# A change to a kernel

A Trainium2 kernel in Tile for eight cores. Each change is traced through the code before it is run; then its result is given, and at the end why.

## The reference

~~~python
import numpy as np
import jax
import jax.numpy as jnp
def _softmax(x, axis=-1):
    return jax.nn.softmax(x, axis=axis)
def _gelu(x):
    return jax.nn.gelu(x, approximate=True)
def _silu(x):
    return jax.nn.silu(x)
def _sigmoid(x):
    return jax.nn.sigmoid(x)
def _layernorm(x, axis=-1, eps=1e-05):
    m = jnp.mean(x, axis=axis, keepdims=True)
    v = jnp.var(x, axis=axis, keepdims=True)
    return (x - m) / jnp.sqrt(v + eps)
def _scatter_add(tgt, idx, src, axis=0):
    return tgt.at[idx].add(src)
def _segment_sum(src, seg, n):
    return jax.ops.segment_sum(src, seg, n)
kernel_name = 'mk_adj_preln_d2_adj_r2_608ef7'
def setup_float32(seed: int=0):
    np.random.seed(seed)
    _w = jnp.asarray
    def _rec_inputs():
        import jax
        import jax.numpy as jnp
        _gk = jax.random.key(0)
        x = -0.0002928 + 1 * jax.random.normal(jax.random.fold_in(_gk, 1), (4096, 256), jnp.float32)
        _a = jax.random.bernoulli(jax.random.fold_in(_gk, 2), 0.000976562, (4096, 4096))
        _a = jnp.logical_or(_a, jnp.swapaxes(_a, -1, -2))
        _a = jnp.logical_or(_a, jnp.eye(4096, dtype=bool))
        _af = _a.astype(jnp.float32)
        adj = _af
        return (x, adj)
    x, adj = _rec_inputs()
    def _L0_gnn_setup():
        import jax, jax.numpy as jnp
        import numpy as np
        N = 4096
        D = 256
        L = 2
        NEG_SLOPE = 0.01
        def _gat_layer(x, W, adj):
            proj = x @ W
            Wh, Ws = jnp.split(proj, 2, axis=-1)
            scores = Wh @ Ws.T
            a = jax.nn.softmax(scores, axis=-1) * adj
            out = a @ Wh
            out = out + x
            return jax.nn.leaky_relu(out, NEG_SLOPE)
        key = jax.random.key(0)
        k1, k2, k3 = jax.random.split(key, 3)
        inputs = jax.random.normal(k1, (N, D), dtype=jnp.float32)
        adj = jax.random.randint(k2, (N, N), 0, 2).astype(jnp.float32)
        W_stack = jax.random.normal(k3, (L, D, 2 * D), dtype=jnp.float32) * (1.0 / np.sqrt(D))
        return {'inputs': inputs, 'adj': adj, 'W_stack': W_stack}
    _L0_gnn_all = _L0_gnn_setup()
    _L0_gnn_in = {k: v for k, v in _L0_gnn_all.items() if k in ('W_stack',)}
    del _L0_gnn_all
    def _L1_gnn_setup():
        import jax, jax.numpy as jnp
        import numpy as np
        N = 4096
        IN_C = 256
        OUT_C = 256
        key = jax.random.key(0)
        k1, k2, k3 = jax.random.split(key, 3)
        adj_matrix = jax.random.uniform(k1, (N, N), dtype=jnp.float32)
        x = jax.random.uniform(k2, (N, IN_C), dtype=jnp.float32)
        weight = jax.random.uniform(k3, (IN_C, OUT_C), dtype=jnp.float32) / 4 - 0.125
        return {'x': x, 'adj_matrix': adj_matrix, 'weight': weight}
    _L1_gnn_all = _L1_gnn_setup()
    _L1_gnn_in = {k: v for k, v in _L1_gnn_all.items() if k in ('weight',)}
    del _L1_gnn_all
    return {'x': x, 'adj': adj, 'L0_gnn_W_stack': _L0_gnn_in['W_stack'], 'L1_gnn_weight': _L1_gnn_in['weight']}
def reference_float32(x, adj, L0_gnn_W_stack, L1_gnn_weight):
    import jax
    import jax.numpy as jnp
    def _L0_gnn_ref(inputs, adj, W_stack):
        import jax, jax.numpy as jnp
        import numpy as np
        N = 4096
        D = 256
        L = 2
        NEG_SLOPE = 0.01
        def _gat_layer(x, W, adj):
            proj = x @ W
            Wh, Ws = jnp.split(proj, 2, axis=-1)
            scores = Wh @ Ws.T
            a = jax.nn.softmax(scores, axis=-1) * adj
            out = a @ Wh
            out = out + x
            return jax.nn.leaky_relu(out, NEG_SLOPE)
        x = inputs
        for l in range(W_stack.shape[0]):
            x = _gat_layer(x, W_stack[l], adj)
        return x
    def _L1_gnn_ref(x, adj_matrix, weight):
        import jax, jax.numpy as jnp
        import numpy as np
        N = 4096
        IN_C = 256
        OUT_C = 256
        n = adj_matrix.shape[0]
        deg = jnp.sum(adj_matrix, axis=1)
        dinv = (deg + 1.0) ** (-0.5)
        aug = dinv[:, None] * (adj_matrix + jnp.eye(n, dtype=adj_matrix.dtype)) * dinv[None, :]
        return jax.nn.relu(aug @ x @ weight)
    h = jnp.maximum(_layernorm(x, axis=-1), 0.0)
    x = x + _L0_gnn_ref(h, adj, L0_gnn_W_stack)
    h = jnp.maximum(_layernorm(x, axis=-1), 0.0)
    x = x + _L1_gnn_ref(h, adj, L1_gnn_weight)
    return x
_drawn_inputs = setup_float32
def setup_float32(seed=0):
    import zlib
    import numpy as np
    out = dict(_drawn_inputs(seed))
    spreads = {}
    factors = {'L0_gnn_W_stack': 3.848}
    for name, (base, spread) in spreads.items():
        noise = np.random.default_rng([zlib.crc32(name.encode()), seed]).standard_normal(out[name].shape)
        drawn = base * np.exp(spread * noise) if base else spread * noise
        out[name] = jnp.asarray(drawn.astype(out[name].dtype))
    for name, factor in factors.items():
        out[name] = (out[name] * factor).astype(out[name].dtype)
    return out
def setup_inputs():
    return {k: jnp.asarray(v).astype(jnp.bfloat16) for k, v in setup_float32(0).items()}
def reference(**inputs):
    out = reference_float32(**{k: v.astype(jnp.float32) for k, v in inputs.items()})
    return jax.tree.map(lambda v: v.astype(jnp.bfloat16), out)
~~~

## The kernel

This version passes the check below.

~~~python
from contextlib import ExitStack
import concourse.bass as bass
import concourse.tile as tile
from concourse import mybir
from concourse.libnrt import PhysicalAddress, get_dma_mask_from_physical, logical_to_physical_core_id
BF = mybir.dt.bfloat16
HF = mybir.dt.float16
F32 = mybir.dt.float32
U32 = mybir.dt.uint32
AF = mybir.ActivationFunctionType
ALU = mybir.AluOpType
AX = mybir.AxisListType
ET = mybir.EngineType
N, D, R, T = 4096, 256, 8, 4
P = 128
EPS = 1e-5
SLOPE = 0.01
def input_shard_spec():
    rows = (("core_a", "core_b", "hbm"), None)
    return {"x": rows, "adj": rows}
def kernel(tc, ins, outs):
    nc = tc.nc
    out = outs[0]
    with ExitStack() as es_:
        pool = lambda name, bufs: es_.enter_context(tc.sbuf_pool(name=name, bufs=bufs))
        pspool = lambda name, bufs: es_.enter_context(tc.psum_pool(name=name, bufs=bufs))
        const, keep, work, ework = pool("const", 1), pool("keep", 1), pool("work", 2), pool("ework", 3)
        adjp, small, snd_p, hTp = pool("adjp", 4), pool("small", 3), pool("snd_p", 4), pool("hTp", 4)
        ps_s, ps_t, ps_o = pspool("ps_s", 4), pspool("ps_t", 2), pspool("ps_o", 2)
        kh = [[keep.tile([P, R, D], HF, name=f"kh{l}_{c}") for c in range(T)] for l in range(2)]
        ks = [[keep.tile([P, R, D], HF, name=f"ks{l}_{c}") for c in range(T)] for l in range(2)]
        gg = [keep.tile([P, R, D], HF, name=f"gg{c}") for c in range(T)]
        og = [kh[0][c][:].bitcast(BF) for c in range(T)]
        cc = es_.enter_context(tc.collective(
            replica_groups=[list(range(R))], shared_outs=[a[:] for a in (*kh[0], *kh[1], *ks[0], *ks[1], *gg)], sems=24,
        ))
        es_.enter_context(tc.manual_schedule(engines={ET.PE, ET.DVE, ET.Activation, ET.Pool, ET.SP}))
        nc.scalar.preload_act_table_set("natural_log_exp_and_others")
        x0 = keep.tile([P, T, D], BF, name="x0")
        xv = ins["x"].rearrange("(q p e) d -> p q e d", p=P, e=2)
        nc.sync.dma_start(out=x0[:, 0, :], in_=xv[:, 0, 0, :])
        wst = [const.tile([P, 2, 512], BF, name=f"wst{l}") for l in range(2)]
        wv = ins["L0_gnn_W_stack"].rearrange("l (k p) e -> l p k e", p=P)
        nc.sync.dma_start(out=wst[0][:], in_=wv[0])
        nc.sync.dma_start(out=x0[:, 1, :], in_=xv[:, 0, 1, :])
        nc.sync.dma_start(out=x0[:, 2:T, :], in_=xv[:, 1, :, :])
        adj = [None] * T
        def rows_of(t):
            return ins["adj"].rearrange("(q p e) n -> q e p n", p=P, e=2)[t // 2, t % 2]
        def load_adj(t, q=None, h=None):
            q = q or nc.gpsimd
            if h != 1:
                adj[t] = adjp.tile([P, N], BF, name="adj")
            src = rows_of(t)
            if h is None:
                q.dma_start(out=adj[t][:], in_=src)
                return
            cut = lambda a: a.rearrange("p (r h f) -> p r h f", r=R, h=2)[:, :, h, :]
            q.dma_start(out=cut(adj[t][:]), in_=cut(src))
        load_adj(0, nc.sync)
        zw = nc.const_aps.tensor(1.0, [P, 512], BF)
        ident = const.tile([P, P], BF, name="ident")
        nc.gpsimd.memset(ident[:], 0.0)
        nc.gpsimd.affine_select(
            out=ident[:], in_=ident[:], compare_op=ALU.not_equal, fill=1.0, base=0,
            pattern=[[-1, P]], channel_multiplier=1,
        )
        identh = const.tile([P, P], HF, name="identh")
        nc.vector.tensor_copy(identh[:], ident[:])
        identf = const.tile([P, P], F32, name="identf")
        nc.vector.tensor_copy(identf[:], ident[:])
        eps_t = const.tile([P, 1], F32, name="eps_t")
        nc.vector.memset(eps_t[:], EPS)
        warm = ps_o.tile([P, 512], F32, name="o")
        def keep_warm(k, w=512):
            for _ in range(k):
                nc.tensor.matmul(warm[:, 0:w], zw[:, 0:P], zw[:, 0:w], start=True, stop=True)
        keep_warm(7)
        at = [[keep.tile([P, R // 2, P, 2], BF, name=f"at{t}_{c}")[:] for c in range(T)] for t in range(T)]
        pair = [gg[2 + q][:].bitcast(BF) for q in range(2)]
        resid = [[keep.tile([P, D], HF, name=f"res{t}") for t in range(T)]] * 2
        xr = [keep.tile([P, D], F32, name=f"xr{t}") for t in range(T)]
        qt = [[keep.tile([P, 2, P], HF, name=f"qt{t}") for t in range(T)]] * 2
        yown = [keep.tile([P, D], HF, name=f"yown{t}") for t in range(T)]
        fo = [y[:].bitcast(BF) for y in yown]
        dinv = keep.tile([P, T], F32, name="dinv")
        ldinv = keep.tile([P, T], F32, name="ldinv")
        deg = keep.tile([P, T], F32, name="deg")
        rdinv = keep.tile([P, T], F32, name="rdinv")
        def bcast(dst, src, sem):
            dst = dst if isinstance(dst, bass.AP) else dst[:]
            src = src if isinstance(src, bass.AP) else src[:]
            inc = cc.remote_dma_broadcast_einops(dst, src, remote_sem=cc.sems[sem], repeat="R p f -> S p R f")
            cc.wait_inc(cc.sems[sem], inc, acquire=[dst])
        def proj_a(l, t, early=0):
            tp = {0: ps_t, 1: ps_s, 2: ps_o}[early].tile([P, 2, P], HF, name=("tp", "s", "o")[early])
            for k in range(2):
                nc.tensor.transpose(tp[:, k, :], resid[l][t][:, k * P:(k + 1) * P], identh[:])
            hT = hTp.tile([P, 2, P], HF, name="hT")
            if l:
                nc.scalar.activation(out=hT[:], in_=tp[:], func=AF.Copy)
            else:
                nc.vector.tensor_copy(hT[:], tp[:])
            return hT
        def send_wh(l, t, snd):
            bcast(kh[l][t], snd[:, 0:D], 16 + l * T + t)
        def proj_b(l, t, hT, early=False):
            if early:
                pw, pj = (ps_s.tile([P, D], F32, name="s")[:] for _ in range(2))
            else:
                both = (ps_t if l else ps_o).tile([P, 512], F32, name="tp" if l else "o")
                pw, pj = both[:, D:], both[:, 0:D]
            snd = snd_p.tile([P, 512], HF, name="snd")
            for m in range(2):
                for k in range(2):
                    nc.tensor.matmul(
                        pw[:, m * P:(m + 1) * P], wst[l][:, k, D + m * P:D + (m + 1) * P], hT[:, k, :],
                        start=k == 0, stop=k == 1,
                    )
            if early:
                nc.scalar.activation(out=snd[:, D:], in_=pw, func=AF.Copy)
                bcast(ks[l][t], snd[:, D:], l * T + t)
            for k in range(2):
                nc.tensor.matmul(pj, hT[:, k, :], wst[l][:, k, 0:D], start=k == 0, stop=k == 1)
            if not early:
                nc.scalar.activation(out=snd[:, D:], in_=pw, func=AF.Copy)
                bcast(ks[l][t], snd[:, D:], l * T + t)
            nc.scalar.activation(out=snd[:, 0:D], in_=pj, func=AF.Copy)
            if not early:
                send_wh(l, t, snd)
            return snd
        def proj_c(l, t, snd):
            tq = ps_o.tile([P, 2, P], HF, name="o")
            for k in range(2):
                nc.tensor.transpose(tq[:, k, :], snd[:, k * P:(k + 1) * P], identh[:])
            nc.vector.tensor_copy(qt[l][t][:], tq[:])
        def adj_tr(t, c, dve=False):
            tp = ps_t.tile([P, R, P], BF, name="tp")
            for r in range(R):
                o = r * 512 + c // 2 * 256 + c % 2
                nc.tensor.transpose(tp[:, r, :], adj[t][:, o:o + 2 * P - 1:2], ident[:])
            if dve:
                nc.vector.tensor_copy(at[t][c].rearrange("p k i h -> p k h i"), tp[:].rearrange("p (k h) i -> p k h i", h=2))
            else:
                nc.scalar.activation(
                    out=at[t][c].rearrange("p k i h -> p k h i"), in_=tp[:].rearrange("p (k h) i -> p k h i", h=2), func=AF.Copy
                )
        mv = small.tile([P, T, 2], F32, name="mv0")
        lv = small.tile([P, T], F32, name="lv0")
        sc = small.tile([P, T], F32, name="sc0")
        cent = [work.tile([P, D], F32, name="f32p" if t % 2 else "f32w") for t in range(T)]
        def ln_bn(t):
            bst = small.tile([P, 6], F32, name="ln_st")
            nc.vector.bn_stats(out=bst[:], in_=x0[:, t, :])
            nc.vector.bn_aggr(out=mv[:, t, :], in_=bst[:])
        def ln_rstd(a, b):
            nc.scalar.activation(out=lv[:, a:b], in_=mv[:, a:b, 1], func=AF.Ln, bias=eps_t[:])
            nc.scalar.activation(out=sc[:, a:b], in_=lv[:, a:b], func=AF.Exp, scale=-0.5)
        def ln_cent(t):
            nc.vector.tensor_scalar(
                out=cent[t][:], in0=x0[:, t, :], scalar1=mv[:, t, 0:1], scalar2=0.0, op0=ALU.subtract, op1=ALU.max
            )
        def ln_mul(t):
            nc.vector.tensor_scalar(out=resid[0][t][:], in0=cent[t][:], scalar1=sc[:, t:t + 1], scalar2=None, op0=ALU.mult)
        snds = []
        ln_bn(0)
        ln_rstd(0, 1)
        ln_cent(0)
        ln_mul(0)
        keep_warm(2, P)
        ln_bn(1)
        ln_rstd(1, 2)
        hT = proj_a(0, 0, True)
        keep_warm(4, P)
        snds.append(proj_b(0, 0, hT, True))
        ln_cent(1)
        ln_bn(2)
        ln_mul(1)
        keep_warm(2, P)
        ln_rstd(2, 3)
        hT = proj_a(0, 1, True)
        ln_cent(2)
        ln_bn(3)
        ln_mul(2)
        keep_warm(2, P)
        snds.append(proj_b(0, 1, hT, True))
        ln_rstd(3, 4)
        send_wh(0, 0, snds[0])
        load_adj(1, h=0)
        send_wh(0, 1, snds[1])
        proj_c(0, 0, snds[0])
        da = [keep.tile([P, D], F32, name=f"da{t}") for t in range(T - 1)]
        djunk = const.tile([P, 16, 64], BF, name="djunk")
        degq = keep.tile([P, 2, 4], F32, name="degq")
        dspread = keep.tile([P, 2, 4, 32], HF, name="dspread")
        ones = const.tile([P, 1], HF, name="ones")
        nc.gpsimd.memset(ones[:], 1.0)
        fold = const.tile([P, 32], F32, name="fold")
        nc.vector.reduce_sum(fold[:], ident[:].rearrange("p (b j) -> p j b", j=32), axis=AX.X)
        def degree_pool(t, b):
            a = da[t]
            nc.gpsimd.tensor_tensor(
                out=a[:], in0=adj[t][:, 0:D] if b == 1 else a[:], in1=adj[t][:, b * D:(b + 1) * D], op=ALU.add
            )
        def load_blocks(t):
            adj[t] = adjp.tile([P, N], BF, name="adj")
            blk = adj[t][:].rearrange("p (k a j) -> p k a j", a=4, j=64)
            src = rows_of(t).rearrange("(a i) (k b j) -> a b i k j", a=4, b=4, j=64)
            nc.gpsimd.memset(blk[0:32, 0, 0, 0:2], 0.0)
            for b in range(4):
                for a in range(4):
                    nc.sync.dma_start(out=blk[b * 32:(b + 1) * 32, :, a, :], in_=src[a, b])
        def block_tr(t, q, h):
            rs = slice(h * 4, h * 4 + 4)
            blk = adj[t][:].bitcast(U32).rearrange("p (r q f) -> p q r f", r=R, q=2)
            nc.vector.transpose(pair[q][:, rs].bitcast(U32), blk[:, q, rs, :])
            if h:
                view = pair[q].rearrange("p r (i e) -> p r i e", e=2)
                for e in range(2):
                    nc.gpsimd.tensor_copy(
                        at[t][2 * q + e].rearrange("p k i h -> p k h i"),
                        view[:, :, :, e].rearrange("p (k h) i -> p k h i", h=2),
                    )
        def degree_q(t, a):
            src = adj[t][:].rearrange("p (k a j) -> p k a j", a=4, j=64)[:, :, a, :]
            nc.scalar.activation(out=djunk[:], in_=src, func=AF.Copy, accum_out=degq[:, t - 2, a:a + 1])
        def degree_sum(t):
            nc.scalar.activation(
                out=djunk[:, 0:4, :], in_=da[t][:].rearrange("p (a j) -> p a j", j=64), func=AF.Copy,
                accum_out=deg[:, t:t + 1],
            )
        def dinv_of(src, a, b):
            d1 = small.tile([P, T], F32, name="d1")
            nc.scalar.activation(out=d1[:, a:b], in_=src, func=AF.Ln, bias=1.0)
            nc.scalar.activation(out=dinv[:, a:b], in_=d1[:, a:b], func=AF.Exp, scale=-0.5)
            nc.scalar.activation(out=ldinv[:, a:b], in_=d1[:, a:b], func=AF.Copy, scale=-0.5)
            nc.scalar.activation(out=rdinv[:, a:b], in_=d1[:, a:b], func=AF.Exp, scale=0.5)
        def degree_spread():
            nc.vector.reduce_sum(degq[:, 0, :], da[2][:].rearrange("p (a j) -> p a j", a=4), axis=AX.X)
            for k in range(2):
                nc.vector.tensor_tensor(
                    out=dspread[:, k], in0=fold[:].unsqueeze(1).to_broadcast([P, 4, 32]),
                    in1=degq[:, k, :].unsqueeze(2).to_broadcast([P, 4, 32]), op=ALU.mult,
                )
        def degree_fin():
            pd = ps_o.tile([P, 2], F32, name="o")
            for k in range(2):
                nc.tensor.matmul(
                    pd[:, k:k + 1], dspread[:, k].rearrange("p a j -> p (a j)"), ones[:], start=True, stop=True
                )
            nc.vector.tensor_copy(deg[:, 2:T], pd[:])
            dinv_of(deg[:, 2:T], 2, T)
        order = ((0, 0), (0, 1), (1, 0), (1, 1), (0, 2), (1, 2), (0, 3), (2, 0), (1, 3), (2, 1), (2, 2), (2, 3))
        order2 = ((0, 0), (1, 0), (0, 1), (1, 1), (0, 2), (2, 0), (0, 3), (1, 2), (2, 1), (1, 3), (2, 2), (2, 3))
        items = [(l, *a) for l in range(2) for a in (*(order, order2)[l], *((3, c) for c in range(T)))]
        viadma = (17, 19, 21, 23, 25, 27)
        area = dict(i=0, j=0)
        scratch = {items[n]: nc.dram_tensor(f"scr{n}", (4, P, D), HF) for n in viadma}
        late = ((1, T - 1),)
        direct = ((0, T - 1), (1, T - 1))
        st = {}
        def s_stage(l, t, c, mid=None, pre=None):
            s = [ps_s.tile([P, 512], F32, name="s") for _ in range(2)]
            if (l, t) not in st:
                st[l, t] = dict(nm=small.tile([P, T], F32, name="nm"), ls=small.tile([P, 2 * T], F32, name="ls"), obs=[], n=0)
            d = st[l, t]
            i = d["n"]
            d["n"] += 1
            nm = d["nm"]
            hm = small.tile([P, 2], F32, name="hm")
            for h in range(2):
                for k in range(2):
                    nc.tensor.matmul(
                        s[h][:], qt[l][t][:, k, :],
                        ks[l][c][:, h::2, k * P:(k + 1) * P], start=k == 0, stop=k == 1,
                    )
                nc.vector.reduce_max(hm[:, h:h + 1], s[h][:], axis=AX.X, negate=True)
                if mid and h == 0:
                    mid()
            nc.vector.tensor_tensor(out=nm[:, i:i + 1], in0=hm[:, 0:1], in1=hm[:, 1:2], op=ALU.min)
            if pre:
                pre()
            e = ework.tile([P, R // 2, P, 2], HF, name="e")
            moved = (l, t, c) in scratch
            ev = e[:].rearrange("p k i h -> p (k i h)")
            for h in range(2):
                eo, ei = e[:, :, :, h], s[h][:].rearrange("p (k i) -> p k i", i=P)
                if moved:
                    eo = ev.rearrange("p (b k j h) -> p k b j h", b=4, k=4, h=2)[:, :, :, :, h]
                    ei = s[h][:].rearrange("p (k b j) -> p k b j", b=4, k=4)
                nc.scalar.activation(
                    out=eo, in_=ei, func=AF.Exp, bias=nm[:, i:i + 1], accum_out=d["ls"][:, h * T + i:h * T + i + 1]
                )
            if moved:
                scr = scratch[l, t, c]
                nc.sync.dma_start(out=scr.ap().rearrange("b p x -> p b x"), in_=ev.rearrange("p (b x) -> p b x", b=4))
                if "t" not in area:
                    area["t"] = adjp.tile([P, N], BF, name="adj")[:].bitcast(HF).rearrange("p (s x) -> p s x", s=4)
                blk = area["t"][:, area["i"] % 2]
                area["i"] += 1
                nc.sync.dma_start(out=blk, in_=scr.ap().rearrange("b (i a) x -> (b i) (a x)", a=4))
                return blk
            return e
        def t_tr(e):
            tp = ps_t.tile([P, R // 2, P, 2], HF, name="tp")
            for k in range(R // 2):
                nc.tensor.transpose(
                    tp[:, k].rearrange("p i h -> p (i h)").bitcast(F32),
                    e[:, k].rearrange("p i h -> p (i h)").bitcast(F32), identf[:],
                )
            return tp
        def t_blocks(n):
            tr = area["t"][:, 2 + area["j"] % 2]
            area["j"] += 1
            nc.vector.transpose(
                tr.bitcast(U32).rearrange("p (k i a) -> p k a i", k=4, a=4),
                es.pop(n).bitcast(U32).rearrange("p (a k j) -> p k a j", a=4, k=4),
            )
            pts[n] = t_mul(*items[n], tr.rearrange("p (k i h) -> p k i h", k=4, h=2))
        def t_mul(l, t, c, tp):
            pt = ework.tile([P, R // 2, P, 2], HF, name="pt")
            nc.vector.tensor_tensor(out=pt[:], in0=tp if isinstance(tp, bass.AP) else tp[:], in1=at[t][c], op=ALU.mult)
            return pt
        def o_stage(l, t, c, pt):
            o = ps_o.tile([P, D], F32, name="o")
            for r in range(R):
                nc.tensor.matmul(o[:], pt[:, r // 2, :, r % 2], kh[l][c][:, r, :], start=r == 0, stop=r == R - 1)
            obs = st[l, t]["obs"]
            if len(obs) < T - 1 or (l, t) not in direct:
                ob = work.tile([P, D], F32, name=f"ob{len(obs)}")
                i = len(obs)
                scaled = "wl" in st[l, t] and (l, t) not in late
                st[l, t].setdefault("scaled", set()).update([i] * scaled)
                nc.scalar.activation(
                    out=ob[:], in_=o[:], func=AF.Copy, scale=st[l, t]["wl"][:, i:i + 1] if scaled else 1.0
                )
                obs.append(ob)
                return None
            return o
        def weights_a(l, t):
            d = st[l, t]
            d["nmin"] = small.tile([P, 1], F32, name="nmin")
            nc.vector.tensor_reduce(out=d["nmin"][:], in_=d["nm"][:], axis=AX.X, op=ALU.min)
            d["w"] = small.tile([P, 2, T], F32, name="w")
            for h in range(2):
                nc.scalar.activation(out=d["w"][:, h, :], in_=d["nm"][:], func=AF.Exp, scale=-1.0, bias=d["nmin"][:])
        def weights_b(l, t):
            d = st[l, t]
            junk = small.tile([P, 2 * T], F32, name="junk")
            lt = small.tile([P, 1], F32, name="lt")
            nc.vector.scalar_tensor_tensor(
                out=junk[:], in0=d["w"][:].rearrange("p h c -> p (h c)"), scalar=1.0, in1=d["ls"][:],
                op0=ALU.mult, op1=ALU.mult, accum_out=lt[:],
            )
            rl = small.tile([P, 1], F32, name="rl")
            nc.vector.reciprocal(rl[:], lt[:])
            wl = small.tile([P, T], F32, name="wl")
            nc.vector.tensor_scalar(out=wl[:], in0=d["w"][:, 0, :], scalar1=rl[:], scalar2=None, op0=ALU.mult)
            d["wl"] = wl
            d["acc"] = resid[l][t]
        def partial(l, t, i):
            d = st[l, t]
            na = hTp.tile([P, D], F32, name="acc")
            if (l, t) in late:
                nc.vector.scalar_tensor_tensor(
                    out=na[:], in0=d["obs"][i][:], scalar=d["wl"][:, i:i + 1], in1=d["acc"][:], op0=ALU.mult, op1=ALU.add
                )
            else:
                ob = d["obs"][i]
                if i not in d["scaled"]:
                    nc.gpsimd.tensor_scalar(
                        out=ob[:], in0=ob[:], scalar1=d["wl"][:, i:i + 1], scalar2=0.0, op0=ALU.mult, op1=ALU.add
                    )
                nc.gpsimd.tensor_tensor(out=na[:], in0=ob[:], in1=d["acc"][:], op=ALU.add)
            d["acc"] = na
        def finish(l, t, o):
            d = st[l, t]
            if o is None:
                pre = d["acc"]
            else:
                pre = work.tile([P, D], F32, name="f32p")
                nc.vector.scalar_tensor_tensor(
                    out=pre[:], in0=o[:], scalar=d["wl"][:, T - 1:T], in1=d["acc"][:], op0=ALU.mult, op1=ALU.add
                )
            if l == 0:
                nc.vector.scalar_tensor_tensor(out=resid[1][t][:], in0=pre[:], scalar=SLOPE, in1=pre[:], op0=ALU.mult, op1=ALU.max)
            else:
                d["pre"] = pre
        def finish_x(t):
            pre = st[1, t]["pre"]
            xo = work.tile([P, D], F32, name="f32w")
            if t == T - 1:
                nc.vector.scalar_tensor_tensor(out=xo[:], in0=pre[:], scalar=SLOPE, in1=pre[:], op0=ALU.mult, op1=ALU.max)
                nc.vector.tensor_tensor(out=xr[t][:], in0=xo[:], in1=x0[:, t, :], op=ALU.add)
            else:
                nc.scalar.activation(out=xo[:], in_=pre[:], func=AF.Relu, scale=1.0 - SLOPE)
                nc.gpsimd.tensor_scalar(out=pre[:], in0=pre[:], scalar1=SLOPE, scalar2=0.0, op0=ALU.mult, op1=ALU.add)
                nc.gpsimd.tensor_tensor(out=pre[:], in0=pre[:], in1=x0[:, t, :], op=ALU.add)
                nc.gpsimd.tensor_tensor(out=xr[t][:], in0=xo[:], in1=pre[:], op=ALU.add)
        def finish_f(t):
            d = st[1, t]
            bst = small.tile([P, 6], F32, name="ln_st")
            nc.vector.bn_stats(out=bst[:], in_=xr[t][:])
            mv = small.tile([P, 2], F32, name="g_mv")
            nc.vector.bn_aggr(out=mv[:], in_=bst[:])
            lv = small.tile([P, 1], F32, name="g_lv")
            nc.scalar.activation(out=lv[:], in_=mv[:, 1:2], func=AF.Ln, bias=eps_t[:])
            sc = small.tile([P, 1], F32, name="g_sc")
            nc.scalar.activation(out=sc[:], in_=lv[:], func=AF.Exp, scale=-0.5, bias=ldinv[:, t:t + 1])
            cen = work.tile([P, D], F32, name="f32w")
            nc.vector.tensor_scalar(
                out=cen[:], in0=xr[t][:], scalar1=mv[:, 0:1], scalar2=0.0, op0=ALU.subtract, op1=ALU.max
            )
            d["g"] = (cen, sc)
        def finish_g(t):
            cen, sc = st[1, t]["g"]
            g = work.tile([P, D], HF, name="g")
            nc.scalar.activation(out=g[:], in_=cen[:], func=AF.Copy, scale=sc[:])
            return g
        def y_a(t, g):
            tp = (ps_t if t else ps_o).tile([P, 2, P], HF, name="tp" if t else "o")
            for k in range(2):
                nc.tensor.transpose(tp[:, k, :], g[:, k * P:(k + 1) * P], identh[:])
            gT = hTp.tile([P, 2, P], HF, name="hT")
            if t == 1:
                nc.scalar.activation(out=gT[:], in_=tp[:], func=AF.Copy)
            else:
                nc.vector.tensor_copy(gT[:], tp[:])
            return gT
        def y_b(t, gT):
            py = ps_t.tile([P, D], F32, name="tp")
            for k in range(2):
                nc.tensor.matmul(py[:], gT[:, k, :], wg[:, k, :], start=k == 0, stop=k == 1)
            nc.scalar.activation(out=yown[t][:], in_=py[:], func=AF.Copy)
            bcast(gg[t], yown[t], 8 + t)
        last_of = {(l, t): max(n for n, i in enumerate(items) if i[:2] == (l, t)) for l in range(2) for t in range(T)}
        zt = [None] * T
        def own_term(t):
            w = wide[:, t, :]
            nc.vector.scalar_tensor_tensor(
                out=w, in0=xr[t][:], scalar=rdinv[:, t:t + 1], in1=yown[t][:], op0=ALU.mult, op1=ALU.add
            )
            return w
        def own_split(t):
            w = own_term(t)
            parts = [work.tile([P, D], BF, name=f"half{k}") for k in range(2)]
            nc.vector.tensor_copy(parts[0][:], w)
            nc.vector.tensor_tensor(out=parts[1][:], in0=w, in1=parts[0][:], op=ALU.subtract)
            return parts
        def z_own(t, parts):
            for p in parts:
                nc.tensor.matmul(zt[t][:], ident[:], p[:], start=False, stop=False)
        done = {}
        def z_part(t, c, first=False):
            done[t] = done.get(t, 0) + 1
            for r in range(R):
                nc.tensor.matmul(
                    zt[t][:], at[t][c][:, r // 2, :, r % 2], gg[c][:, r, :], start=first and r == 0, stop=done[t] == T and r == R - 1
                )
        def z_fin(t, w=None):
            zx = zt[t]
            if w is not None:
                zx = work.tile([P, D], F32, name="f32p")
                nc.vector.tensor_tensor(out=zx[:], in0=zt[t][:], in1=w, op=ALU.add)
            nc.vector.scalar_tensor_tensor(
                out=fo[t], in0=zx[:], scalar=dinv[:, t:t + 1], in1=xr[t][:], op0=ALU.mult, op1=ALU.max
            )
        es, pts = {}, {}
        tps = {}
        def t_first(n):
            tps[n] = t_tr(es.pop(n))
        def t_last(n):
            pts[n] = t_mul(*items[n], tps.pop(n))
        def t_step(n):
            t_first(n)
            t_last(n)
        def between(n):
            if n == 1:
                adj_tr(1, 1)
            if n >= 2:
                if n not in viadma:
                    t_first(n)
                run_stages("a")
        NI = len(items)
        adj_tr(0, 0, True)
        adj_tr(0, 1)
        hT = proj_a(0, 2, 2)
        es[0] = s_stage(*items[0], mid=lambda: proj_c(0, 1, snds[1]), pre=lambda: snds.append(proj_b(0, 2, hT)))
        ln_cent(3)
        ln_mul(3)
        es[1] = s_stage(*items[1], pre=lambda: adj_tr(0, 2))
        hT = proj_a(0, 3, 2)
        t_step(0)
        aq = [None, None, None, (0, 3), (1, 2), (1, 3)]
        dq = [(t, b) for t in (0, 1, 2) for b in range(1, N // D)]
        stages = []
        def run_stages(only=""):
            ready = [a for a in stages if not only or a[0] == only]
            stages[:] = [a for a in stages if only and a[0] != only]
            for kind, t_, arg in ready:
                if kind[0] == "w":
                    stages.append((kind[1:], t_, arg))
                elif kind == "l":
                    l_, t_ = t_
                    finish(l_, t_, None)
                    if l_:
                        finish_x(t_)
                    stages.append((("wa", "wwwf" if t_ == 0 else "wwwz")[l_], t_, None))
                elif kind == "a":
                    stages.append(("wb" if only else "b", t_, proj_a(1, t_)))
                elif kind == "b":
                    stages.append(("wc", t_, proj_b(1, t_, arg)))
                elif kind == "c":
                    proj_c(1, t_, arg)
                elif kind == "z":
                    continue
                elif kind == "f":
                    stages.append(("g", t_, finish_f(t_)))
                elif kind == "g":
                    stages.append(("wwwya", t_, finish_g(t_)))
                elif kind == "ya":
                    stages.append(("yb", t_, y_a(t_, arg)))
                else:
                    y_b(t_, arg)
        ends = {last_of[k]: k for k in last_of}
        for n in range(NI - 2):
            lt_prev, lt_cur, lt_next = ends.get(n - 1), ends.get(n), ends.get(n + 1)
            run_stages()
            if lt_next:
                weights_a(*lt_next)
            if lt_cur:
                weights_b(*lt_cur)
                partial(*lt_cur, 0)
                partial(*lt_cur, 1)
            if n < 2:
                if n == 1:
                    t_step(1)
                    o_stage(*items[0], pts.pop(0))
                    adj_tr(1, 0, True)
            if n + 2 < NI:
                es[n + 2] = s_stage(*items[n + 2], pre=lambda: between(n))
            if n >= 2 and n not in viadma:
                t_last(n)
            run_stages()
            if n >= 2:
                o = o_stage(*items[n - 1], pts.pop(n - 1))
                if lt_cur:
                    partial(*lt_cur, T - 2)
                if o is not None:
                    finish(*lt_prev, o)
                    stages.append(("wa", lt_prev[1], None))
                elif lt_prev:
                    partial(*lt_prev, T - 1)
                    stages.append(("wl", lt_prev, None))
            if n in viadma:
                t_blocks(n)
            if n == 0:
                snds.append(proj_b(0, 3, hT))
            if n == 1:
                load_adj(1, h=1)
                load_blocks(2)
                nc.gpsimd.dma_start(out=wst[1][:], in_=wv[1])
                wg = const.tile([P, 2, D], BF, name="wg")
                nc.gpsimd.dma_start(out=wg[:], in_=ins["L1_gnn_weight"].rearrange("(k p) e -> p k e", p=P))
                load_blocks(3)
            if n in (2, 3):
                proj_c(0, n, snds[n])
            if 1 < n < len(aq) and aq[n]:
                adj_tr(*aq[n], n % 2 == 0)
            for _ in range(3 if n < 6 or n > 12 else 0):
                if dq and n >= 2:
                    degree_pool(*dq.pop(0))
            for b in ((0, 1), (2,), (3,), (4,), (5,), (6,), (7,))[n - 6] if 6 <= n < 13 else ():
                block_tr(2 + b // 4, b // 2 % 2, b % 2)
            if n in (14, 17, 19, 21):
                degree_q(3, (14, 17, 19, 21).index(n))
            if n in (18, 20):
                degree_sum((n - 18) // 2)
            if n == 25:
                degree_spread()
            if n == 26:
                degree_fin()
            if n == 22:
                dinv_of(deg[:, 0:2], 0, 2)
        l3 = (1, T - 1)
        weights_a(*l3)
        t_step(NI - 2)
        finish_f(1)
        o_stage(*items[NI - 3], pts.pop(NI - 3))
        t_step(NI - 1)
        g1 = finish_g(1)
        weights_b(*l3)
        partial(*l3, 0)
        partial(*l3, 1)
        o_stage(*items[NI - 2], pts.pop(NI - 2))
        partial(*l3, 2)
        gT1 = y_a(1, g1)
        o = o_stage(*items[NI - 1], pts.pop(NI - 1))
        finish(*l3, o)
        finish_x(3)
        y_b(1, gT1)
        zt[0] = ps_s.tile([P, D], F32, name="s")
        z_part(0, 0, True)
        finish_f(3)
        for t in (1, 2, 3):
            zt[t] = ps_s.tile([P, D], F32, name="s")
        z_part(1, 0, True)
        g3 = finish_g(3)
        finish_f(2)
        z_part(2, 0, True)
        z_part(3, 0, True)
        gT3 = y_a(3, g3)
        g2 = finish_g(2)
        z_part(0, 1)
        y_b(3, gT3)
        gT2 = y_a(2, g2)
        z_part(1, 1)
        y_b(2, gT2)
        z_part(2, 1)
        z_part(3, 1)
        wide = adjp.tile([P, N], BF, name="adj")[:].bitcast(F32).rearrange("p (k d) -> p k d", d=D)
        own = own_split(3)
        ow = [own_term(t) for t in range(3)]
        z_part(0, 3)
        z_part(0, 2)
        z_fin(0, ow[0])
        z_own(3, own)
        z_part(1, 2)
        z_part(1, 3)
        z_fin(1, ow[1])
        z_part(2, 2)
        z_part(2, 3)
        z_fin(2, ow[2])
        z_part(3, 2)
        z_part(3, 3)
        z_fin(3)
        ov = out.rearrange("(r q p e) d -> q e p r d", r=R, p=P, e=2)
        for arm in tc.SwitchCoreId([ET.Pool, ET.SP], n=128):
            me = arm.logical % R
            home = arm.logical - me
            phys = [logical_to_physical_core_id(home + r, arm.node_id_4) for r in range(R)]
            masks = [get_dma_mask_from_physical(p, phys[0]) for p in phys]
            to = PhysicalAddress.from_phys(phys[0])
            if me:
                for t in range(T):
                    cc.remote_dma(
                        og[t][:, me, :], fo[t], remote_sem=cc.sems[12 + t],
                        pid=to.pnc, routing_id=to.rid, dma_engine_mask=masks[me],
                    )
                continue
            for t in (0, 1, 2):
                nc.sync.dma_start(out=ov[t // 2, t % 2, :, 0, :], in_=fo[t])
                if t == 2:
                    nc.sync.dma_start(out=ov[1, 1, :, 0, :], in_=fo[3])
                for u in ((t,), (t,), (2, 3))[t]:
                    cc.wait_inc(cc.sems[12 + u], sum(m.bit_count() for m in masks[1:]), acquire=[og[u][:, 1:, :]])
                    nc.sync.dma_start(out=ov[u // 2, u % 2, :, 1:, :], in_=og[u][:, 1:, :])
~~~

## The check

Each version is built for the chip and then run in the instruction-level simulator with its race detector on. The run must end, and the outputs must be finite and agree with the reference within bounds. A version can fail by a data race, a semaphore race, a deadlock, NaN or inf, wrong values, a read of memory that it has not written, or a refusal by the build. The simulator fills memory that was never written with NaN and refuses most reads of bytes that still belong to an earlier tile. Tile gives a tile its slot at its first write; tiles of one tag take their slots in the order in which the code first writes them, while other ready work may be reordered; a deadlock over slots is found when the kernel is built. The race detector takes semaphore waits and drains, with what follows from them, as order. Queue order serves between TensorE's matmuls and transposes, except in the row-tile case below; on another engine it does not order a compute instruction's write after an earlier compute instruction's read, whatever the distance. It also counts as data races, when nothing orders them, two engines on one PSUM bank and 32-partition quadrant, reads included; two matmuls from different row tiles of one tiling mode into one bank and quadrant; and two Pool instructions in which different Q7 cores both read or both write the same 16 partitions, the cores being counted from each operand's start partition. A wait on an engine's compute instruction covers its earlier compute instructions. Most reads of SBUF or PSUM bytes last written under another tensor's name are refused, padding included.

## Change 1, to the kernel above

~~~diff
--- before.py
+++ after.py
@@ -26,6 +26,7 @@
         pspool = lambda name, bufs: es_.enter_context(tc.psum_pool(name=name, bufs=bufs))
         const, keep, work, ework = pool("const", 1), pool("keep", 1), pool("work", 2), pool("ework", 3)
         adjp, small, snd_p, hTp = pool("adjp", 4), pool("small", 3), pool("snd_p", 4), pool("hTp", 4)
+        ep = pool("ep", 4)
         ps_s, ps_t, ps_o = pspool("ps_s", 4), pspool("ps_t", 2), pspool("ps_o", 2)
         kh = [[keep.tile([P, R, D], HF, name=f"kh{l}_{c}") for c in range(T)] for l in range(2)]
         ks = [[keep.tile([P, R, D], HF, name=f"ks{l}_{c}") for c in range(T)] for l in range(2)]
@@ -253,8 +254,10 @@
         order = ((0, 0), (0, 1), (1, 0), (1, 1), (0, 2), (1, 2), (0, 3), (2, 0), (1, 3), (2, 1), (2, 2), (2, 3))
         order2 = ((0, 0), (1, 0), (0, 1), (1, 1), (0, 2), (2, 0), (0, 3), (1, 2), (2, 1), (1, 3), (2, 2), (2, 3))
         items = [(l, *a) for l in range(2) for a in (*(order, order2)[l], *((3, c) for c in range(T)))]
-        viadma = (17, 19, 21, 23, 25, 27)
-        area = dict(i=0, j=0)
+        where = {it: [j for j in items if j[:2] == it[:2]].index(it) for it in items}
+        viadma = (19, 21, 23, 25, 27)
+        starts = [[m for m in range(2, 8 * T) if m - (4 if m in viadma else 2) == n] for n in range(8 * T)]
+        area = dict(i=0)
         scratch = {items[n]: nc.dram_tensor(f"scr{n}", (4, P, D), HF) for n in viadma}
         late = ((1, T - 1),)
         direct = ((0, T - 1), (1, T - 1))
@@ -262,10 +265,9 @@
         def s_stage(l, t, c, mid=None, pre=None):
             s = [ps_s.tile([P, 512], F32, name="s") for _ in range(2)]
             if (l, t) not in st:
-                st[l, t] = dict(nm=small.tile([P, T], F32, name="nm"), ls=small.tile([P, 2 * T], F32, name="ls"), obs=[], n=0)
+                st[l, t] = dict(nm=keep.tile([P, T], F32, name=f"nm{l}{t}"), ls=keep.tile([P, 2 * T], F32, name=f"ls{l}{t}"), obs=[])
             d = st[l, t]
-            i = d["n"]
-            d["n"] += 1
+            i = where[l, t, c]
             nm = d["nm"]
             hm = small.tile([P, 2], F32, name="hm")
             for h in range(2):
@@ -280,7 +282,7 @@
             nc.vector.tensor_tensor(out=nm[:, i:i + 1], in0=hm[:, 0:1], in1=hm[:, 1:2], op=ALU.min)
             if pre:
                 pre()
-            e = ework.tile([P, R // 2, P, 2], HF, name="e")
+            e = ep.tile([P, R // 2, P, 2], HF, name="e")
             moved = (l, t, c) in scratch
             ev = e[:].rearrange("p k i h -> p (k i h)")
             for h in range(2):
@@ -296,7 +298,7 @@
                 nc.sync.dma_start(out=scr.ap().rearrange("b p x -> p b x"), in_=ev.rearrange("p (b x) -> p b x", b=4))
                 if "t" not in area:
                     area["t"] = adjp.tile([P, N], BF, name="adj")[:].bitcast(HF).rearrange("p (s x) -> p s x", s=4)
-                blk = area["t"][:, area["i"] % 2]
+                blk = area["t"][:, area["i"] % 3]
                 area["i"] += 1
                 nc.sync.dma_start(out=blk, in_=scr.ap().rearrange("b (i a) x -> (b i) (a x)", a=4))
                 return blk
@@ -310,8 +312,7 @@
                 )
             return tp
         def t_blocks(n):
-            tr = area["t"][:, 2 + area["j"] % 2]
-            area["j"] += 1
+            tr = area["t"][:, 3]
             nc.vector.transpose(
                 tr.bitcast(U32).rearrange("p (k i a) -> p k a i", k=4, a=4),
                 es.pop(n).bitcast(U32).rearrange("p (a k j) -> p k a j", a=4, k=4),
@@ -443,13 +444,13 @@
             return w
         def own_split(t):
             w = own_term(t)
-            parts = [work.tile([P, D], BF, name=f"half{k}") for k in range(2)]
-            nc.vector.tensor_copy(parts[0][:], w)
-            nc.vector.tensor_tensor(out=parts[1][:], in0=w, in1=parts[0][:], op=ALU.subtract)
+            parts = [wide[:, 4, :].bitcast(BF)[:, k * D:(k + 1) * D] for k in range(2)]
+            nc.vector.tensor_copy(parts[0], w)
+            nc.vector.tensor_tensor(out=parts[1], in0=w, in1=parts[0], op=ALU.subtract)
             return parts
         def z_own(t, parts):
             for p in parts:
-                nc.tensor.matmul(zt[t][:], ident[:], p[:], start=False, stop=False)
+                nc.tensor.matmul(zt[t][:], ident[:], p, start=False, stop=False)
         done = {}
         def z_part(t, c, first=False):
             done[t] = done.get(t, 0) + 1
@@ -537,8 +538,12 @@
                     t_step(1)
                     o_stage(*items[0], pts.pop(0))
                     adj_tr(1, 0, True)
-            if n + 2 < NI:
-                es[n + 2] = s_stage(*items[n + 2], pre=lambda: between(n))
+            if not starts[n]:
+                between(n)
+            for i, m in enumerate(starts[n]):
+                es[m] = s_stage(*items[m], pre=None if i else lambda: between(n))
+            if n in viadma:
+                t_blocks(n)
             if n >= 2 and n not in viadma:
                 t_last(n)
             run_stages()
@@ -552,8 +557,6 @@
                 elif lt_prev:
                     partial(*lt_prev, T - 1)
                     stages.append(("wl", lt_prev, None))
-            if n in viadma:
-                t_blocks(n)
             if n == 0:
                 snds.append(proj_b(0, 3, hT))
             if n == 1:
~~~

### Trace

1. Hunks in order.
 - A new pool `ep` with 4 slots.
 - `where` gives each item its place in its row; `viadma` loses 17; `starts` lists which `s_stage` calls run at each n; `area["j"]` goes.
 - `nm` and `ls` move from `small` to `keep`, one pair per (l, t); index `i` comes from `where`.
 - Tag `e` moves from `ework` (3 slots) to `ep` (4).
 - The landing quarter becomes `area["i"] % 3`, and the transpose output is always quarter 3.
 - `half0`/`half1` leave `work`; the two parts lie in `wide[:, 4, :]`.
 - The main loop runs `starts[n]`, calls `between(n)` itself if that list is empty, and does `t_blocks(n)` before `o_stage`.

2. `starts` by hand. NI = 32. Moved items 19, 21, 23, 25, 27 start at n = 15, 17, 19, 21, 23; all others at m − 2. So starts[0]=[2], starts[14]=[16], starts[15]=[17, 19], starts[16]=[18], starts[17]=[21], starts[18]=[20], starts[23]=[27], starts[24]=[26], starts[25]=[], starts[26]=[28], starts[29]=[31]. Items 0 and 1 are started before the loop. Each item starts exactly once. At n = 25 the explicit `between(25)` keeps `run_stages("a")`, so the stage cadence stays as it was. At n = 15 only i = 0 passes `pre`, so `between(15)` runs once.

3. Does an early score read `qt` or `ks` before the projection that fills it is traced? Item 19 is (1,1,1) and item 21 is (1,2,0).
 - Row (0,1) ends at item 8: "wl" is appended at n = 9, `finish` at 10, `proj_a` at 11, `proj_b` at 12, `proj_c` at 13. Item 19 at n = 15 follows it.
 - Row (0,2) ends at 11: "wl" at 12, `finish` at 13, `proj_a` in `between(14)`, `proj_b` at the start of 15, `proj_c(1,2)` at the start of 16. Item 21 at n = 17 follows by one trip. Item 23 reads `ks[1][2]` at n = 19, after its broadcast at 15.
 - Row (0,3) ends at 15 and is direct: "wa" at 16, `proj_a` in `between(17)`, `proj_b` at the start of 18, `proj_c(1,3)` at the start of 19. `ks[1][3]` is first read by item 22 at n = 20, then by 25 at n = 21 and 27 at n = 23.
 No score is traced ahead of its operands.

4. `i = where[l, t, c]` against `obs`. `o_stage` still goes in item order, so `len(obs)` equals the place in the row. Row (1,1) is 17, 19, 23, 25, with places 0 to 3. `weights_a` comes at last − 1, when every score of the row has been written (row (1,1) at n = 24, its last score at 21). All four `nm` columns and eight `ls` columns have a writer first.

5. Quarters of `area["t"]`: 19→0, 21→1, 23→2, 25→0, 27→1. Item 25 lands at n = 21; quarter 0 was read by `t_blocks(19)` at n = 19. Item 27 lands at n = 23; quarter 1 was read at n = 21, as `t_blocks(n)` runs in its own trip. All these accesses are to one named tile, so the access tracking sees each overlap. Quarter 3 is now rewritten by each `t_blocks`; the previous reader is the `tensor_tensor` of `t_mul`. Same-queue order alone would not order this write after that read, but both go through the same tile, and Tile emits the wait for a tracked WAR. The former two-quarter rotation already reused a quarter in this manner.

6. First write of `area["t"]` is still at n = 15, as the fifth `adj` tile, so one earlier tile must be released. `adj[0]` is last read by `degree_pool(0, 15)`: 12 entries pop at n = 2..5 and entries 13 to 15 at n = 13. `wide` is the sixth; `adj[1]` has its last degree read by n = 18. No slot cycle.

7. `e` slots: write order is …, 16, 17, 19, 18, 21, 20, 23, 22, … . A moved `e` is freed by its outgoing DMA, the others by `t_first`. Item 18's fourth predecessor is 15: the four before it are 15, 16, 17, 19, so it needs one of their slots to be free, and `t_first(15)` ran in `between(15)`. For 21 the freed one is 16, transposed in `between(16)`. For 20 it is 17, whose `t_first` is in `between(17)`, before. For 23 it is 19, freed by DMA. For 26 it is 25, 24 or older by the same pattern. No wait on a later instruction.

8. PSUM at n = 15: `ps_s` has 4 slots. Item 17 reuses those of 15, item 19 those of 16, whose exponentials precede on ScalarE. TensorE between them does `t_tr(15)`, holding one `tp` until `t_last(15)`; nothing else asks for `tp` in that window. At n = 17, now not moved, `t_first(17)` and `proj_a(1, 3)` take the two `tp` slots, as n = 14 already does; ScalarE frees one and `t_mul` the other. `pt` has 3 slots with n − 1 and n live. No deadlock follows.

9. Item 17 now takes the ordinary path: `(l, t, c) in scratch` is false, `e` keeps its normal layout, `between(17)` calls `t_first` and `t_last(17)` follows. Moved items call only `t_blocks`. Both paths agree on `viadma`.

10. `wide[:, 4, :]` is 256 fp32 of the 8 such rows in 8192 B; its bfloat16 view has 512 elements, cut at 0 and 256. VectorE writes both halves before `z_own` reads them, under the name of `wide`; rows 0 to 3 go to `own_term`. Operands `ident` and `p` are both bfloat16, legal as before.

11. Space per partition, with 32 B padding.
 - `keep` 131232, including 16 × 32 new.
 - `const` 8384.
 - `work` 13312 (f32p and f32w 4096, ob0–ob3 8192, g 1024).
 - `pt` 6144 and `e` 8192.
 - `adjp` 32768.
 - `small` 15 × 96 = 1440.
 - `snd_p` 4096.
 - `hTp` 6144.
 The sum is 211712 B. The Trainium skill's SBUF page gives about 208 KiB usable, about 212,800 B, leaving about 1,100 B. Growth is +2048 − 2048 + 512 − 192 = 320 B over the passing code. The margin is thin, and the bytes behind `const_aps` are not printed, so a small refusal risk remains. On printed bytes it fits.

12. Weighing: no fault is found. The riskiest new access is item 21's read of `qt[1][2]` at n = 17, closed by `proj_c(1, t_, arg)` at the start of n = 16. Next is the space total. The forecast is a pass.

Verdict before the run: it passes the check (chance of passing: 80 in 100).

### Result

The version passed the check.

## Why change 1 passed

A near version gave wrong values:

~~~text
AssertionError: relative error 7.733439e-02 > 2e-2
assert 0.07733438662145665 < 0.02
~~~

From that version to this one:

~~~diff
--- before.py
+++ after.py
@@ -258,5 +258,5 @@
         viadma = (19, 21, 23, 25, 27)
         starts = [[m for m in range(2, 8 * T) if m - (4 if m in viadma else 2) == n] for n in range(8 * T)]
-        area = dict(i=0, j=0)
+        area = dict(i=0)
         scratch = {items[n]: nc.dram_tensor(f"scr{n}", (4, P, D), HF) for n in viadma}
         late = ((1, T - 1),)
@@ -266,5 +266,5 @@
             s = [ps_s.tile([P, 512], F32, name="s") for _ in range(2)]
             if (l, t) not in st:
-                st[l, t] = dict(nm=small.tile([P, T], F32, name="nm"), ls=small.tile([P, 2 * T], F32, name="ls"), obs=[])
+                st[l, t] = dict(nm=keep.tile([P, T], F32, name=f"nm{l}{t}"), ls=keep.tile([P, 2 * T], F32, name=f"ls{l}{t}"), obs=[])
             d = st[l, t]
             i = where[l, t, c]
@@ -299,5 +299,5 @@
                 if "t" not in area:
                     area["t"] = adjp.tile([P, N], BF, name="adj")[:].bitcast(HF).rearrange("p (s x) -> p s x", s=4)
-                blk = area["t"][:, area["i"] % 2]
+                blk = area["t"][:, area["i"] % 3]
                 area["i"] += 1
                 nc.sync.dma_start(out=blk, in_=scr.ap().rearrange("b (i a) x -> (b i) (a x)", a=4))
@@ -313,6 +313,5 @@
             return tp
         def t_blocks(n):
-            tr = area["t"][:, 2 + area["j"] % 2]
-            area["j"] += 1
+            tr = area["t"][:, 3]
             nc.vector.transpose(
                 tr.bitcast(U32).rearrange("p (k i a) -> p k a i", k=4, a=4),
~~~

Moved items now start four trips early: `m - (4 if m in viadma else 2) == n`. In trip n the line `es[m] = s_stage(*items[m], ...)` is traced before `t_blocks(n)`. So when item n + 4 lands in `area["t"]`, items n and n + 2 are both still unread, and three landing quarters are needed.

`blk = area["t"][:, area["i"] % 3]` gives them: 19→0, 21→1, 23→2, 25→0, 27→1. Quarter 0 is rewritten at n = 21, after `t_blocks(19)`; quarter 1 at n = 23, after `t_blocks(21)`. Quarter 2 is now a landing place, so `tr = area["t"][:, 3]` keeps the transpose's output out of it.

The near version had `area["i"] % 2`: 19→0, 21→1, 23→0, 25→1, 27→0. At n = 19 item 23 lands on item 19 before `t_blocks(19)` reads it; likewise 25 on 21 and 27 on 23. Tile keeps traced order (write, then read), so no race is reported, and three items use another item's finite exponentials: the relative error 7.733439e-02.

The deciding rule comes from the code: a ring needs a slot for every item landed and unread at the write, plus one for the new item. The earlier kernel led by two trips, so two quarters sufficed.

On a chip. No chip run of this version is shown, and a pass in the simulator leaves that open.

The trace in hindsight. The forecast was right. Step 5 decided it, on the quarters and the trips in which they are reread. It did not say why two quarters fail: at n = 19 item 23 is landed before `t_blocks(19)`. Step 12 named item 21's read of `qt[1][2]` as riskiest, while the near version failed at the landing quarters.

Step 7 left one holder as a guess, "25, 24 or older". The write order up to item 26 is 22, 25, 24, 27, 26, so item 26 needs one of the four slots to be free; item 22's is freed by `t_first(22)` at n = 22, and its conclusion stands.

The result settles step 11's doubt about space.

To carry over. When a producer is started further ahead in a software pipeline, count the items landed but not yet read at the moment of the new write, in traced order within the trip. Check that the buffer's modulus is at least that count plus the new item, since Tile orders a too-early overwrite without any race.
